# Macaron layer: routed experts, windowed sink attention, routed experts again

A Trainium2 kernel in raw Bass, and a series of changes to it. Each change is traced through the code, then its result is given.

The kernel runs a routed expert phase over 4096 tokens, then causal windowed attention with sink keys, then a second routed expert phase. Each engine has its own program, software-pipelined over batches of four 128-token tiles, and semaphores alone order the engines. PE scores each tile twice: `score` feeds the maxima on DVE, and `turned_score` adds onto the window mask from `masks` the scores with the negated maximum, carried in column `HD` of `qk`, before ACT takes the exponential. Pool rotates queries and keys into three rotating `qk` buffers, copies values into `vaug` and scatters rows to expert slots. Several PSUM banks are shared through `Bank.take`, which makes PE wait for the reader of a bank's previous contents, while counts in `vec_chain` and `pool_chain` order dependent instructions within DVE and Pool.

## The inputs

The reference program's inputs, by name, type and shape:

~~~text
L0_attn_x: float32 [8, 512, 128]
L0_attn_Wq: float32 [128, 128]
L0_attn_Wk: float32 [128, 64]
L0_attn_Wv: float32 [128, 64]
L0_attn_Wo: float32 [128, 128]
L0_attn_head_scales: float32 [8]
L0_attn_head_dirs: float32 [8, 3]
L0_ffn_gate_w: float32 [16, 128]
L0_ffn_w1: float32 [16, 128, 512]
L0_ffn_w2: float32 [16, 512, 128]
~~~

## The kernel

This version passes the check below. Parts that the changes do not touch are left out, as marked.

~~~python
from contextlib import ExitStack
import numpy as np
import concourse.bass as bass
from concourse import mybir
F32 = mybir.dt.float32
BF16 = mybir.dt.bfloat16
I32 = mybir.dt.int32
ALU = mybir.AluOpType
ACT = mybir.ActivationFunctionType
X = mybir.AxisListType.X
P = 128
B, T, D = 8, 512, 128
TOKENS = B * T
TILES = TOKENS // P
TB = T // P
H, KV, HD = 8, 4, 16
G = H // KV
SINKS = 4
E, FF = 16, 512
CAP = 320
PAIRS = E // 2
HALF = P // 2
PC = 2 * CAP // P
FC = FF // P
ROW = D + 4
MEAN, RSTD, WEIGHT, TOKEN = D, D + 1, D + 2, D + 3
NOWHERE = 8000.0
EPS = 1e-5
SCALE = 0.25
MASKED = -1e30
PAYS = 4
RG = P // KV
HEADS = H + KV
SINK_FROM = 2
ST = TB - SINK_FROM
# ... lines 36 to 85 left out
    def __init__(self, sem):
        self.sem, self.base, self.local, self.turn = sem, 0, 0, None
# ... lines 88 to 101 left out
    def take(self, eng, i, sem, reads, wait=lambda eng, s, value: eng.wait_ge(s, value)):
        if self.last is not None:
            s, value, at = self.last
            v = value(at if isinstance(at, int) == isinstance(i, int) else i - 1)
            if not isinstance(v, int) or v > 0:
                wait(eng, s, v)
        self.last = (sem, reads, i)
# ... lines 109 to 111 left out
def macaron(nc, x, Wq, Wk, Wv, Wo, head_scales, head_dirs, gate_w, w1, w2, out):
# ... lines 113 to 116 left out
    slots_d = [nc.dram_tensor(f"slots{i}", (E * CAP, ROW), F32, kind="Internal").ap() for i in range(2)]
    x1_d = nc.dram_tensor("x1", (TOKENS, D), F32, kind="Internal").ap()
# ... lines 119 to 126 left out
    with ctx:
        def sb(name, shape, dt=F32):
            return ctx.enter_context(nc.sbuf_tensor(name, shape, dt))
        def sem(name):
            return ctx.enter_context(nc.semaphore(name))
# ... lines 132 to 209 left out
        on = sb("on", [P, D])
        oT = sb("oT", [P, P])
        sc = [ctx.enter_context(nc.psum_tensor(f"sc{i}", [P, 2, 512], F32)) for i in range(2)]
        b4, b5, b6, b7 = (ctx.enter_context(nc.psum_tensor(f"b{i}", [P, 512], F32)) for i in (4, 5, 6, 7))
        hid = [sc[0][:, 0, 0:CAP], sc[0][:, 1, 0:CAP], sc[1][:, 0, 0:CAP], sc[1][:, 1, 0:CAP]]
        yps = [b6[:, 0:CAP], b7[:, 0:CAP]]
        b7s = b7[:, 2 * D:2 * D + H * SINKS]
        tables_in = sem("tables_in")
        weights_in = sem("weights_in")
        fresh_made = sem("fresh_made")
        fresh_out = [sem("fresh_out0"), sem("fresh_out1")]
        x_in = [sem("x_in0"), sem("x_in1")]
        x_copied = sem("x_copied")
# ... lines 223 to 267 left out
        a_ksink = sem("a_ksink")
        a_vs = sem("a_vs")
        a_vsink = sem("a_vsink")
        qk_turned = sem("qk_turned")
        qk_copied = sem("qk_copied")
        v_copied = sem("v_copied")
        s_ready = sem("s_ready")
        s_maxed = sem("s_maxed")
        sink_ready = sem("sink_ready")
        nm_ready = sem("nm_ready")
        qn_turned = sem("qn_turned")
        qn_copied = sem("qn_copied")
        sinks_cleared = sem("sinks_cleared")
# ... lines 281 to 292 left out
        N_WEIGHTS = 8
        def wait(eng, s, value):
            if not isinstance(value, int) or value > 0:
                eng.wait_ge(s, value)
        def wait_apart(eng, s, value):
            if isinstance(value, int):
                return wait(eng, s, value)
            value = eng.to_reg(value)
            eng.wait_ge(tables_in, 48)
            eng.wait_ge(s, value)
        def has(i, n):
            return not isinstance(i, int) or 0 <= i < n
        def sweep(eng, step, start, lo, hi, stop, counts=()):
            for i in range(start, lo):
                step(i)
# ... lines 308 to 313 left out
            for i in range(hi, stop):
                step(i)
        def sweep2(eng, step, start, lo, hi, stop, counts=()):
            for i in range(start, lo):
                step(i, i // 2, i % 2)
# ... lines 319 to 327 left out
        E_LO, E_HI = 1, PAIRS - 1
        E2_LO, E2_HI = 2, PAIRS - 2
        HALVES = (range(0, TB // 2), range(TB // 2, TB))
        LAST = 2 * B - 1
        def scattered_of(b):
            return scattered[b % PAYS], 16 * TB * ((B + b) // PAYS)
        def tiles(n, k):
            return xall[:, bass.ds(n, k), :]
        def rotate(v, link, u, bb):
            half, h = HD // 2, HEADS
            two = slice(2 * u, 2 * u + 2)
            v.tensor_tensor(roped[:, two], qkv[:, two], cos4[:, two].unsqueeze(2).to_broadcast([P, 2, h, HD]), ALU.mult)
            v.tensor_tensor(rtmp[:, two, :, 0:half], qkv[:, two, :, half:], sin4[:, two, 0:half].unsqueeze(2).to_broadcast([P, 2, h, half]), ALU.mult)
            link(v.tensor_tensor(rtmp[:, two, :, half:], qkv[:, two, :, 0:half], sin4[:, two, half:].unsqueeze(2).to_broadcast([P, 2, h, half]), ALU.mult))
            v.tensor_tensor(qk[bb % 3][:, two, :, 0:HD], roped[:, two], rtmp[:, two], ALU.add).then_inc(a_roped, 1)
        def sink_tile(b, t):
            return b * ST + t - SINK_FROM
        block = ctx.enter_context(nc.Block())
        @block.sync
        def _(sp):
            def load(b):
                wait(sp, x_in[b % 2], 16 * (b // 2))
# ... lines 350 to 364 left out
            for g in range(G):
                sp.dma_start(wqkv[:, KV * HD * g:KV * HD * (g + 1)].rearrange("p (j d) -> p j d", d=HD),
                             Wq.rearrange("p (j g d) -> p g j d", g=G, d=HD)[:, g]).then_inc(weights_in, 16)
            sp.dma_start(wqkv[:, D:D + KV * HD], Wk).then_inc(weights_in, 16)
            sp.dma_start(wqkv[:, D + KV * HD:2 * D], Wv).then_inc(weights_in, 16)
            sp.dma_start(wo[:, :], Wo).then_inc(weights_in, 16)
            for g in range(G):
# ... lines 372 to 381 left out
                def step(p):
                    g = p + g0
                    first_pair, last_pair = isinstance(p, int) and p == 0, isinstance(p, int) and p == PAIRS - 1
                    if not last_pair:
                        sp.wait_ge(rows_in, (g + 1) * 16)
                        sp.dma_start(rows[:, bass.ds(p + 1, 1)], slots_p[phase][bass.ds(p + 1, 1)].rearrange("a p c w -> p a c w")).then_inc(rows_in, 16)
                    if not first_pair:
                        sp.wait_ge(e_yps[1], g)
                        sp.dma_start(w2s[1][:], w2_e[bass.ds(p * 2 + 1, 1)].rearrange("e p c d -> (e p) c d")).then_inc(w2_in[1], 16)
                    if last_pair and phase == 1:
                        return
                    nxt = 0 if last_pair else p * 2 + 2
                    sp.wait_ge(e_hid, (g * 2 + 1) * FC)
                    sp.dma_start(w1s[0][:, :], w1[bass.ds(nxt, 1)].rearrange("e p f -> (e p) f")).then_inc(w1_in[0], 16)
                    sp.wait_ge(e_hid, (g * 2 + 2) * FC)
                    sp.dma_start(w1s[1][:, :], w1[bass.ds(nxt + 1, 1)].rearrange("e p f -> (e p) f")).then_inc(w1_in[1], 16)
                    sp.wait_ge(e_yps[0], g + 1)
                    sp.dma_start(w2s[0][:], w2_e[bass.ds(nxt, 1)].rearrange("e p c d -> (e p) c d")).then_inc(w2_in[0], 16)
# ... lines 400 to 419 left out
        def _(pe):
            mm, turn = nc.tensor.matmul, nc.tensor.transpose
            bank4, bank5, bank6, bank7 = Bank(), Bank(), Bank(), Bank()
            def warm(n, into=sc[1][:, 1, :]):
                for _ in range(n):
                    mm(into, identb, cht[:, 0:512], start=True, stop=True)
            pe.wait_ge(tables_in, 48)
            bank6.take(pe, 0, gw_copied, lambda i: 1)
            turn(b6[:, 0:E], gw[:, :], ident[0:E, 0:E]).then_inc(gw_turned, 1)
            def r_turn(g, i, g_of, bank, ps, normed, ts=range(TB)):
                bank.take(pe, i, r_xnT, lambda i: g_of(i) + 1)
                for t in ts:
                    pe.wait_ge(r_xn, normed + (t + 1))
                    last = turn(ps[:, P * t:P * (t + 1)], xn[:, t, :], ident)
                last.then_inc(r_turned, 1)
            def r_logit(g, i, g_of, bank, ps, ts=range(TB)):
                pe.wait_ge(r_xnT, g + 1)
                bank.take(pe, i, r_diff, lambda i: g_of(i) + 1)
                for t in ts:
                    last = mm(ps[:, E * t:E * (t + 1)], xnT[:, t, :], gwT[:, :], start=(t == ts[0]), stop=(t == ts[-1]), skip_group_check=True)
                last.then_inc(r_logits, 1)
            def r_ranks(g, i, g_of, bank, ps, ts=range(TB)):
                n = len(ts)
                pe.wait_ge(r_onehot, g + 1)
                if bank is not None:
                    bank.take(pe, i, r_based, lambda i: g_of(i) + 1)
                mm(ps[:, 0:n * E], tab16["upto"], onehot[:, ts[0]:ts[0] + n].rearrange("p t e -> p (t e)"), start=True, stop=False, skip_group_check=True)
                for t in range(n):
                    last = mm(ps[:, E * (t + 1):E * (n + 1)].rearrange("p (t e) -> p t e", e=E), tab16["ones"],
                              onehot[:, ts[0] + t:ts[0] + t + 1, :].to_broadcast([P, n - t, E]), start=False, stop=(t == n - 1), skip_group_check=True)
                last.then_inc(r_rank, 1)
# ... lines 451 to 459 left out
            def experts(phase):
                g0 = PAIRS * phase
                def turn_in(p):
                    g = p + g0
                    wait(pe, e_rows, (max(g - 2, g0) if isinstance(p, int) else g - 2) * PC)
                    for c in range(PC):
                        pe.wait_ge(e_xn, g * PC + (c + 1))
# ... lines 467 to 496 left out
                def step(p):
                    if has(p, PAIRS):
                        up(p, 0)
                    if has(p - 1, PAIRS):
                        down(p - 1, 1)
                    if has(p, PAIRS):
                        up(p, 1)
                    if has(p + 1, PAIRS):
                        turn_in(p + 1)
                        if isinstance(p, int) and p == -1:
                            warm(3)
                    elif has(p, PAIRS):
                        turn_back(p - 1)
                    if has(p, PAIRS):
                        down(p, 0)
                    if has(p - 1, PAIRS) and not (isinstance(p, int) and p == PAIRS - 1):
                        turn_back(p - 1)
# ... lines 514 to 528 left out
            warm(8)
            def a_turn(bb, b):
                bank6.take(pe, b, a_xnT, lambda b: b + 4)
                for t in range(TB):
                    pe.wait_ge(a_xn, bb * TB + (t + 1))
                    last = turn(b6[:, P * t:P * (t + 1)], an[:, t, :], ident)
                last.then_inc(a_turned, 1)
# ... lines 536 to 548 left out
            def turn_qn(n, t, b):
                pe.wait_ge(nm_ready, n + 1)
                bank6.take(pe, b, qn_copied, lambda b: b * TB + t + 1)
                for g in range(G):
                    last = turn(b6[:, P * g:P * (g + 1)], qk[b % 3][:, t, KV * g:KV * (g + 1), :].rearrange("p h c -> p (h c)"), ident)
                last.then_inc(qn_turned, 1)
            def masks(n, t, h, maxed):
                wait(pe, s_maxed, maxed)
                lo = 0 if t else 1
                table = tab16["turned_window1" if t == 1 else "turned_window"].rearrange("p (b q) -> p b q", b=2)
                for jj in range(2):
                    bank = sc[h][:, jj, :].rearrange("p (b g q) -> p b g q", b=2, g=G)
                    mm(bank[:, lo:], identb, table[:, lo:].unsqueeze(2).to_broadcast([P, 2 - lo, G, P]),
                       start=True, stop=False, skip_group_check=True)
            def score(t, j, g):
                lo = 0 if t else P
                rows_j = slice(RG * j, RG * j + HD)
                bank = sc[j // 2][:, j % 2, :].rearrange("p (g k) -> p g k", g=G)
                return mm(bank[:, g, lo:2 * P], qkT[rows_j, t, P * g:P * (g + 1)],
                          qkT[rows_j, t - 1:t + 1, G * P:] if t else qkT[rows_j, t, G * P:],
                          start=(g == 0), stop=(g == G - 1), skip_group_check=True)
            def turned_score(t, j, kb):
                rows_j = slice(RG * j, RG * j + HD + 1)
                bank = sc[j // 2][:, j % 2, :].rearrange("p (b g q) -> p b g q", b=2, g=G)
                return mm(bank[:, kb], qkT[rows_j, t - 1 + kb, G * P:], qnT[t % 2][rows_j], start=False, stop=(kb == 1), skip_group_check=True)
            def both_scores(c, tc, k, t, h):
                fresh_half, old_half = has(c, TILES), has(k, TILES)
                if old_half:
                    pe.wait_ge(qn_copied, k + 1)
                    masks(k, t, 1 - h, c * 2 + h if fresh_half else c * 2)
                if fresh_half:
                    pe.wait_ge(qk_copied, c + 1)
                    if c == 1:
                        pe.wait_ge(s_maxed, 1 + h)
                    wait(pe, st_exp, c * 2 - 3 + h)
                for i in range(2):
                    for jj in range(2):
                        if fresh_half:
                            last_s = score(tc, 2 * h + jj, i)
                            if i and jj:
                                last_s.then_inc(s_ready, 1)
                    for jj in range(2):
                        if old_half and (i or t):
                            last_t = turned_score(t, 2 * (1 - h) + jj, i)
                            if i and jj:
                                last_t.then_inc(st_ready, 1)
# ... lines 595 to 601 left out
            def turned_sinks(k, t, b):
                pe.wait_ge(qn_copied, k + 1)
                bank4.take(pe, b, ps_exp, lambda b: sink_tile(b, t) + 1)
                mm(b4[:, 0:G * P], ksinkb[:, :, :].rearrange("p j s -> p (j s)"), qnT[t % 2][:].rearrange("p g q -> p (g q)"), start=True, stop=True).then_inc(ps_ready, 1)
            def sink_values(b):
                bank7.take(pe, b, a_vsink, lambda b: b + 1)
                pe.wait_ge(v_copied, b * TB + 1)
                mm(b7[:, 0:P], tab["repeat"][0:SINKS, :],
                   vaug[0:SINKS, 0].rearrange("p j c -> p (j c)"), start=True, stop=True).then_inc(a_vs, 1)
            def values(n, t):
                pe.wait_ge(v_copied, n + 1)
                wait(pe, u_copied, n)
                wait(pe, o_normed, n)
                pe.wait_ge(st_exp, n * 2 + 2)
                first = 0 if t else 1
                for kb in range(first, 2):
                    for j in range(KV):
                        last = mm(b5[2 * HD * j:2 * HD * (j + 1), 0:G * P], vaug[:, t - 1 + kb, j, :],
                                  probs[t % 2][:, j, kb].rearrange("p g q -> p (g q)"),
                                  start=(kb == first), stop=(t < SINK_FROM and kb == 1), skip_group_check=True)
                if t < SINK_FROM:
                    last.then_inc(pv_ready, 1)
            def sink_product(t, bb):
                pe.wait_ge(ps_exp, sink_tile(bb, t) + 1)
                pe.wait_ge(a_vsink, bb + 1)
                mm(b5[:, 0:G * P], vsink[bb % 2][:, :], psT[t % 2][:, :], start=False, stop=True, skip_group_check=True).then_inc(pv_ready, 1)
            def turn_sums(n):
                pe.wait_ge(u_copied, n + 1)
                for g in range(G):
                    last = turn(b5[:, P * (G + g):P * (G + g + 1)], ou[:, g, :], ident)
                last.then_inc(u_turned, 1)
            def turn_out(n, b, d, t=0):
                pe.wait_ge(o_normed, n + 1)
                if t >= SINK_FROM:
                    pe.wait_ge(o_copied, n)
                else:
                    bank4.take(pe, b, o_copied, lambda b: b * TB + d + 1)
                turn(b4[:, 3 * P:4 * P], on[:, :], ident).then_inc(o_turned, 1)
            def project(n, b, d):
                pe.wait_ge(o_copied, n + 1)
                bank7.take(pe, b, x_added, lambda b: b * TB + d + 1)
                mm(b7[:, 0:D], oT[:, :], wo[:, :], start=True, stop=True).then_inc(wo_ready, 1)
            def step(b):
                for t in range(TB):
# ... lines 646 to 675 left out
                    if t < 2 and has(b + 2, B):
                        a_project(b + 2, b, t)
                        if t == 1 and b == -2:
                            warm(5)
                    if has(e, TILES) and te >= SINK_FROM:
                        sink_product(te, be)
                    if has(f, TILES):
                        project(f, b, t - 2)
                    if t == 3 and has(b - 1, B):
                        r_turn(b - 1 + B, b, lambda i: i - 1 + B, bank4, b4, (b - 1 + B) * TB)
            def closing():
                full, late = LAST - 1, (LAST, LAST + 1)
                both_scores(TILES, 0, TILES - 1, TB - 1, 0)
                r_logit(full, B, lambda i: full, bank7, b7)
                turn_sums(TILES - 2)
                values(TILES - 1, TB - 1)
                sink_product(TB - 1, B - 1)
                turned, logits, ranks = sc[1][:, 0, :], sc[0][:, 0, :], sc[0][:, 1, :]
                bank_t, bank_l, bank_r = Bank(), Bank(), Bank()
                r_ranks(full, B, lambda i: full, bank_r, ranks)
                turn_out(TILES - 2, B, -2)
                r_turn(late[0], B, lambda i: late[0], bank_t, turned, LAST * TB, HALVES[0])
                project(TILES - 2, B, -2)
                turn_sums(TILES - 1)
                r_logit(late[0], B, lambda i: late[0], bank_l, logits, HALVES[0])
                turn_out(TILES - 1, B, -1)
                project(TILES - 1, B, -1)
                r_ranks(late[0], B, lambda i: late[0], bank_r, ranks, HALVES[0])
                warm(6, b5[:, :])
                r_turn(late[1], B, lambda i: late[1], bank_t, turned, LAST * TB, HALVES[1])
                warm(2, b5[:, :])
                r_logit(late[1], B, lambda i: late[1], bank_l, logits, HALVES[1])
                r_ranks(late[1], B, lambda i: late[1], bank_r, ranks, HALVES[1])
            for b in range(-3, B):
                step(b)
            closing()
            pe.wait_ge(st_exp, 2 * TILES)
            pe.wait_ge(u_copied, TILES)
            bank4.drain(pe, 0)
            bank6.drain(pe, 0)
# ... lines 716 to 718 left out
        def _(act):
            act.wait_ge(gw_turned, 1)
            nc.scalar.copy(gwT[:, :], b6[:, 0:E]).then_inc(gw_copied, 1)
            def normalise(n0, dst, r, nb, done, which=range(TB)):
                for t in which:
                    nc.scalar.activation(dst[:, t, :], tiles(n0 + t, 1).rearrange("p a d -> p (a d)"), ACT.Identity,
                                         scale=r[:, t:t + 1], bias=nb[:, t:t + 1]).then_inc(done, 1)
            def r_norm_wait(g):
                wait_apart(act, r_turned, min(g, LAST))
                wait_apart(act, r_shift, g + 1)
            def r_copy(g, ps=b4, ts=range(TB)):
                act.wait_ge(r_turned, g + 1)
                wait(act, r_logits, min(g, LAST))
                nc.scalar.copy(xnT[:, ts[0]:ts[-1] + 1].rearrange("p t c -> p (t c)"), ps[:, P * ts[0]:P * (ts[-1] + 1)]).then_inc(r_xnT, 1)
            def r_exps(g, ts=range(TB)):
                act.wait_ge(r_diff, g + 1)
                some = slice(ts[0], ts[-1] + 1)
                nc.scalar.activation(lexp[:, some].rearrange("p t e -> p (t e)"), ldiff[:, some].rearrange("p t e -> p (t e)"), ACT.Exp).then_inc(r_exp, 1)
            def r_pay(b, ts=range(TB)):
                act.wait_ge(*scattered_of(b))
                nc.scalar.copy(pay[b % PAYS][:, ts[0]:ts[-1] + 1, 0:D], tiles(b * TB + ts[0], len(ts))).then_inc(r_payx, 1)
# ... lines 740 to 765 left out
                def step(p):
                    if has(p, PAIRS):
                        gelus(p, 0)
                    if has(p - 1, PAIRS):
                        y_copy(p - 1, 1)
                    if has(p, PAIRS):
                        gelus(p, 1)
                        y_copy(p, 0)
# ... lines 774 to 777 left out
            def a_norm_wait(bb):
                wait_apart(act, a_turned, bb)
                wait_apart(act, a_shift, bb + 1)
            def qkv_copy(bb, half):
# ... lines 782 to 785 left out
                nc.scalar.copy(vall[:, bass.ds(bb * TB + 2 * half, 2)].rearrange("p u k d -> p u (k d)"),
                               b6[:, :].rearrange("p (u c) -> p u c", u=2)[:, :, D + KV * HD:]).then_inc(a_qkv_copied, 1)
            def sums_copy(f):
                act.wait_ge(pv_ready, f + 1)
                wait(act, u_turned, f)
                nc.scalar.copy(ou[:].rearrange("p g q -> p (g q)"), b5[:, 0:G * P]).then_inc(u_copied, 1)
            def out_copy(f):
                act.wait_ge(o_turned, f + 1)
                wait(act, wo_ready, f)
                nc.scalar.copy(oT[:, :], b4[:, 3 * P:4 * P]).then_inc(o_copied, 1)
            def qk_copy(d, td):
                act.wait_ge(qk_turned, d + 1)
                nc.scalar.copy(qkT[:, td, :], b4[:, 0:3 * P]).then_inc(qk_copied, 1)
            def qn_copy(k, t):
                act.wait_ge(qn_turned, k + 1)
                nc.scalar.copy(qnT[t % 2][:].rearrange("p g q -> p (g q)"), b6[:, 0:G * P]).then_inc(qn_copied, 1)
            def exps(k, t, h):
                act.wait_ge(st_ready, k * 2 + h + 1)
                wait(act, pv_ready, k - 1)
                if t:
                    nc.scalar.activation(probs[t % 2][:, 2 * h:2 * h + 2].rearrange("p j b g q -> p j (b g q)"),
                                         sc[h][:], ACT.Exp).then_inc(st_exp, 1)
                else:
                    nc.scalar.activation(probs[0][:, 2 * h:2 * h + 2, 1].rearrange("p j g q -> p j (g q)"),
                                         sc[h][:, :, G * P:2 * G * P], ACT.Exp).then_inc(st_exp, 1)
            def sink_exps(k, t, b):
                act.wait_ge(ps_ready, sink_tile(b, t) + 1)
                wait(act, pv_ready, k - 1)
                nc.scalar.activation(psT[t % 2][:, :], b4[:, 0:G * P], ACT.Exp).then_inc(ps_exp, 1)
            def anT_copy(bb):
                act.wait_ge(a_turned, bb + 1)
                wait(act, a_qkv, bb * 2)
                nc.scalar.copy(anT[:].rearrange("p t c -> p (t c)"), b6[:, :]).then_inc(a_xnT, 1)
            def step(b):
                for t in range(TB):
                    k = b * TB + t
                    d, e, f = k + 2, k - 1, k - 2
                    td, te = (t + 2) % TB, (t - 1) % TB
                    if has(f, TILES):
                        sums_copy(f)
                    if t == 0 and has(b - 2, B):
                        r_copy(b - 2 + B)
                    if has(e, TILES):
                        exps(e, te, 1)
                    if has(k, TILES):
                        qn_copy(k, t)
                    if has(d, TILES):
                        qk_copy(d, td)
                    if t == 1 and has(b + 3, B) and b > -2:
                        a_norm_wait(b + 3)
                        normalise((b + 3) * TB, an, arstd, anbias, a_xn, (0, 1))
                    if t == 3 and has(b - 1, B):
                        r_norm_wait(b - 1 + B)
                        normalise((b - 1) * TB, xn, rstd[0], nbias, r_xn, (0, 1))
                    if has(k, TILES):
                        exps(k, t, 0)
                    if has(f, TILES):
                        out_copy(f)
                    if has(k, TILES) and t >= SINK_FROM:
                        sink_exps(k, t, b)
                    if t == 2 and has(b + 3, B):
                        anT_copy(b + 3)
                    if t < 2 and has(b + 2, B):
                        qkv_copy(b + 2, t)
                    if t == 1 and has(b + 3, B):
                        if b <= -2:
                            a_norm_wait(b + 3)
                            normalise((b + 3) * TB, an, arstd, anbias, a_xn, (0, 1))
                        normalise((b + 3) * TB, an, arstd, anbias, a_xn, (2, 3))
                    if t == 3 and has(b - 1, B):
                        normalise((b - 1) * TB, xn, rstd[0], nbias, r_xn, (2, 3))
                    if t == 0 and has(b - 2, B):
                        r_exps(b - 2 + B)
                        r_pay(b - 2)
            def closing():
                turned = sc[1][:, 0, :]
                sums_copy(TILES - 2)
                r_copy(LAST - 1)
                exps(TILES - 1, TB - 1, 1)
                r_exps(LAST - 1)
                r_pay(B - 2)
                r_norm_wait(LAST)
                normalise((B - 1) * TB, xn, rstd[1], nbias, r_xn, HALVES[0])
                out_copy(TILES - 2)
                r_copy(LAST, turned, HALVES[0])
                sums_copy(TILES - 1)
                out_copy(TILES - 1)
                r_exps(LAST, HALVES[0])
                r_pay(B - 1, HALVES[0])
                r_norm_wait(LAST + 1)
                normalise((B - 1) * TB, xn, rstd[1], nbias, r_xn, HALVES[1])
                r_copy(LAST + 1, turned, HALVES[1])
                r_exps(LAST + 1, HALVES[1])
                r_pay(B - 1, HALVES[1])
# ... lines 880 to 884 left out
        def _(dve):
            v = nc.vector
            chain = Count(vec_chain)
            def link(ins, wait=wait):
                ins.then_inc(vec_chain, 1)
                wait(dve, vec_chain, chain.up())
            def mark(ins):
                ins.then_inc(vec_chain, 1)
                return chain.up()
            def need(value):
                wait(dve, vec_chain, value)
            def fresh_ranks():
                v.tensor_copy(base[:, :], tab["base"])
                link(v.tensor_copy(tok_now[:, :], tab["token"]))
            def means(n0, st, m, ve, done, ts=range(TB)):
# ... lines 900 to 905 left out
                link(ins)
                v.tensor_scalar(ve[:, some], m[:, some, 1], EPS, None, ALU.add).then_inc(done, 1)
            def shift(m, r, nb, done, ts=range(TB)):
                some = slice(ts[0], ts[-1] + 1)
                v.scalar_tensor_tensor(nb[:, some], m[:, some, 0], -1.0, r[:, some], ALU.mult, ALU.mult).then_inc(done, 1)
            def r_shift_of(g, s, ts=range(TB)):
                dve.wait_ge(r_rstd, g + 1)
                wait(dve, r_xn, min(g, LAST) * TB)
                shift(mv[s], rstd[s], nbias, r_shift, ts)
            def r_route(g, s, n, before, ps, ts=range(TB)):
# ... lines 916 to 919 left out
                need(largest)
                v.tensor_tensor(ldiff[:, some], logits, lmax[:, some].unsqueeze(2).to_broadcast([P, n_ts, E]), ALU.subtract).then_inc(r_diff, 1)
                dve.wait_ge(r_diff, g + 1)
                candidates = mark(v.scalar_tensor_tensor(cand[:, some], ldiff[:, some], 0.0, tab["descend"].unsqueeze(1).to_broadcast([P, n_ts, E]), ALU.is_equal, ALU.mult))
                need(candidates)
                chosen = mark(v.tensor_reduce(first[:, some], cand[:, some], X, ALU.max))
                need(chosen)
                v.tensor_tensor(onehot[:, some], cand[:, some], first[:, some].unsqueeze(2).to_broadcast([P, n_ts, E]), ALU.is_equal).then_inc(r_onehot, 1)
                wait(dve, scattered[s], before)
                v.tensor_copy(pay[s][:, some, MEAN], mv[n][:, some, 0])
                v.tensor_copy(pay[s][:, some, RSTD], rstd[n][:, some])
                v.tensor_copy(pay[s][:, some, TOKEN], tok_now[:, some])
                v.tensor_scalar(tok_now[:, some], tok_now[:, some], float(T), None, ALU.add)
            def r_places(g, ps=b7, ts=range(TB)):
                n_ts, some = len(ts), slice(ts[0], ts[-1] + 1)
                dve.wait_ge(r_rank, g + 1)
                link(v.tensor_tensor(place[:, some], ps[:, 0:n_ts * E].rearrange("p (t e) -> p t e", e=E),
                                     base[:, :].unsqueeze(1).to_broadcast([P, n_ts, E]), ALU.add))
                v.tensor_tensor(base[:, :], ps[:, n_ts * E:(n_ts + 1) * E], base[:, :], ALU.add).then_inc(r_based, 1)
            def r_slot(g, s, ts=range(TB)):
                some = slice(ts[0], ts[-1] + 1)
                v.tensor_tensor(place[:, some], place[:, some], onehot[:, some], ALU.mult)
                dve.wait_ge(r_exp, g + 1)
                summed = mark(v.tensor_reduce(lsum[:, some], lexp[:, some], X, ALU.add))
                v.tensor_scalar(limit[:, some], first[:, some], -float(CAP), float((E + 1) * CAP), ALU.mult, ALU.add)
                need(summed)
                slotted = mark(v.tensor_reduce(slot[:, some], place[:, some], X, ALU.add))
                doubled = mark(v.tensor_scalar(lsum[:, some], lsum[:, some], 2.0, None, ALU.mult))
                need(slotted)
                link(v.tensor_tensor(valid[:, some], slot[:, some], limit[:, some], ALU.is_lt))
                v.reciprocal(pay[s][:, some, WEIGHT], lsum[:, some])
                link(v.scalar_tensor_tensor(slot[:, some], slot[:, some], NOWHERE, valid[:, some], ALU.subtract, ALU.mult))
                v.tensor_scalar(slot_i[s][:, some], slot[:, some], NOWHERE, None, ALU.add).then_inc(r_slots, 1)
            def r_place(g, s, ps=b7, ts=range(TB)):
                r_places(g, ps, ts)
                r_slot(g, s, ts)
# ... lines 956 to 977 left out
            def experts(phase):
                g0 = PAIRS * phase
                def norm(p):
# ... lines 981 to 983 left out
                    for c in range(PC):
                        r = rows[:, bass.ds(p, 1), c, :].rearrange("p a w -> p (a w)")
                        v.tensor_scalar(en[:, c, :], r[:, 0:D], r[:, MEAN:MEAN + 1], r[:, RSTD:RSTD + 1], ALU.subtract, ALU.mult).then_inc(e_xn, 1)
                def copy_in(p):
                    g = p + g0
                    dve.wait_ge(e_turned, g + 1)
                    wait(dve, e_hid, g * (2 * FC))
                    v.tensor_copy(enT[:, 0:4, :].rearrange("p c q -> p (c q)"), b4[:, :])
                    v.tensor_copy(enT[:, 4, :], b5[:, 0:P]).then_inc(e_xT, 1)
                def add_back(p, u, before):
                    g = p + g0
# ... lines 995 to 1001 left out
                def step(p, j, u):
                    if has(p + 1, PAIRS):
                        norm(p + 1)
                        copy_in(p + 1)
                    if has(p - 1, PAIRS):
                        add_back(p - 1, (u + 1) % 2, j + (u - 1) + g0 // 2)
# ... lines 1008 to 1076 left out
            def step(b):
                for t in range(TB):
                    k = b * TB + t
                    c, f = k + 1, k - 2
                    tc = (t + 1) % TB
                    if t == 0 and has(b + 3, B):
                        dve.wait_ge(a_rstd, b + 4)
                        shift(amv, arstd, anbias, a_shift)
                    if has(c, TILES):
                        maxima(c, tc, 0)
                    if t == 3 and b == -2:
                        dve.wait_ge(a_qkv_copied, 2)
                        rotate(v, link, 1, 0)
                    if has(f, TILES):
                        output(f)
                    if t == 0 and has(b, B):
                        sink_rows_of(b)
                        sink_keys(b)
                    if t == 1 and has(b - 2, B):
                        r_places(b - 2 + B)
                    if t == 3 and has(b - 1, B):
                        r_shift_of(b - 1 + B, 0)
                    if t == 3 and has(b + 2, B):
                        bend(b + 2)
                    if t == 2 and has(b - 1, B):
                        dve.wait_ge(x_added, b * TB)
                        dve.wait_ge(r_xn, (b - 1 + B) * TB)
                        means((b - 1) * TB, stats, mv[0], veps[0], r_var)
                    if has(c, TILES):
                        maxima(c, tc, 1)
                        least(c, tc, b + (t + 1) // TB)
                    if t == 1 and has(b - 2, B):
                        r_slot(b - 2 + B, (b - 2) % PAYS)
                    if t == 3 and has(b + 4, B):
                        a_means(b + 4)
                    if t == 0 and has(b - 2, B):
                        r_route(b - 2 + B, (b - 2) % PAYS, 0, scattered_of(b - 2)[1], b7)
                    if has(f, TILES):
                        add(f)
                if b == B - 1:
                    r_means_half(0)
            def closing():
                logits, ranks = sc[0][:, 0, :], sc[0][:, 1, :]
                r_route(LAST - 1, (B - 2) % PAYS, 0, scattered_of(B - 2)[1], b7)
                r_shift_of(LAST, 1, HALVES[0])
                output(TILES - 2)
                r_place(LAST - 1, (B - 2) % PAYS, ranks)
                add(TILES - 2)
                output(TILES - 1)
                r_route(LAST, (B - 1) % PAYS, 1, scattered_of(B - 1)[1], logits, ts=HALVES[0])
                add(TILES - 1)
                r_means_half(1)
                r_place(LAST, (B - 1) % PAYS, ranks, HALVES[0])
                r_shift_of(LAST + 1, 1, HALVES[1])
                r_route(LAST + 1, (B - 1) % PAYS, 1, scattered_of(B - 1)[1], logits, ts=HALVES[1])
                r_place(LAST + 1, (B - 1) % PAYS, ranks, HALVES[1])
# ... lines 1133 to 1138 left out
        def _(pool):
            gp = nc.gpsimd
            chain = Count(pool_chain)
            def link(ins):
                ins.then_inc(pool_chain, 1)
                pool.wait_ge(pool_chain, chain.up())
            gp.memset(fresh[:, :, 0:TOKEN], 0.0).then_inc(fresh_made, 1)
            gp.memset(fresh[:, :, TOKEN], NOWHERE).then_inc(fresh_made, 1)
            link(gp.memset(nhalf[:], -0.5))
            gp.memset(vaug[:, :, :, HD:2 * HD], 1.0)
            for i in range(3):
                link(gp.memset(qk[i][:, :, :, HD:], 0.0))
                link(gp.memset(qk[i][:, :, H:, HD:HD + 1], 1.0))
            gp.memset(ksinkb[:], 0.0).then_inc(sinks_cleared, 1)
            def rstds(g, ve, r, var, done):
                pool.wait_ge(var, g + 1)
                gp.tensor_tensor(r[:, :], ve[:, :], nhalf[:, 0], ALU.pow).then_inc(done, 1)
            def rstds_of_two(g):
                pool.wait_ge(r_var, g + 2)
                gp.tensor_tensor(rstd_b[:, g:g + 2], veps_b[:, g:g + 2], nhalf[:], ALU.pow).then_inc(r_rstd, 2)
            def scatter(g, s, phase, which=range(TB)):
                wait_apart(pool, r_slots, g + 1)
                wait_apart(pool, r_payx, g + 1)
                for t in which:
                    gp.indirect_dma_start(out=slots_d[phase], out_offset=bass.IndirectOffsetOnAxis(ap=slot_i[s][:, t:t + 1], axis=0),
                                          in_=pay[s][:, t, :], in_offset=None, bounds_check=E * CAP - 1, oob_is_err=False).then_inc(scattered[s], 16)
            for k in range(3):
                rstds(k, veps[k], rstd[k], r_var, r_rstd)
            pool.wait_ge(fresh_out[0], 16 * PAIRS)
            for k in range(B):
                scatter(k, k % PAYS, 0)
# ... lines 1170 to 1173 left out
            def experts(phase):
                g0 = PAIRS * phase
                to = out_rows if phase else x1_d
                def step(p, j, u):
                    for c in range(PC):
                        wait_apart(pool, e_rows, (p + g0) * PC + (c + 1))
                        gp.indirect_dma_start(out=to, out_offset=bass.IndirectOffsetOnAxis(ap=ytok[u][:, c:c + 1], axis=0),
                                              in_=yrow[u][:, c, :], in_offset=None, bounds_check=TOKENS - 1, oob_is_err=False).then_inc(e_scattered[u], 16)
                sweep2(pool, step, 0, E2_LO, E2_HI, PAIRS)
            pool.wait_ge(x_copied, 16)
            experts(0)
            def rope(bb, u):
                wait(pool, a_bent, bb)
                wait(pool, qn_turned, (bb - 2) * TB)
                if not u or bb:
                    pool.wait_ge(a_qkv_copied, bb * 2 + u + 1)
                    rotate(gp, link, u, bb)
            def step(b):
                for t in range(TB):
                    k = b * TB + t
                    d = k + 2
                    if t < 3 and 0 <= b - 3:
                        scatter(b - 3 + B, (b - 3) % PAYS, 1, (t + 1,))
                    if t == 3 and isinstance(b, int) and b == 1:
                        pool.wait_ge(fresh_out[1], 16 * PAIRS)
                    if t == 2 and has(b - 1, B):
                        rstds(b - 1 + B, veps[0], rstd[0], r_var, r_rstd)
                    if t == 3 and has(b + 4, B):
                        rstds(b + 4, aveps, arstd, a_var, a_rstd)
                    if t == 1 and has(b + 2, B):
                        wait(pool, nm_ready, k + 2)
                        rope(b + 2, 0)
                    if t == 2 and has(b + 2, B):
                        wait(pool, nm_ready, k + 2)
                        rope(b + 2, 1)
                    if t == 3 and has(b - 2, B):
                        scatter(b - 2 + B, (b - 2) % PAYS, 1, (0,) if b < B - 1 else range(TB))
                    if has(d, TILES):
                        pool.wait_ge(a_qkv_copied, (b + (t + 2) // TB) * 2 + 2)
                        wait(pool, pv_ready, k)
                        gp.tensor_copy(vaug[:, (t + 2) % TB, :, 0:HD], vall[:, bass.ds(d, 1)].rearrange("p a k d -> p (a k) d")).then_inc(v_copied, 1)
            def rstds_of_half(h):
                ts = HALVES[h]
                pool.wait_ge(r_var, LAST + h + 1)
                gp.tensor_tensor(rstd[1][:, ts[0]:ts[-1] + 1], veps[1][:, ts[0]:ts[-1] + 1], nhalf[:, 0, ts[0]:ts[-1] + 1], ALU.pow).then_inc(r_rstd, 1)
            def closing():
                rstds_of_half(0)
                scatter(LAST - 1, (B - 2) % PAYS, 1, (0, 1, 2))
                rstds_of_half(1)
                scatter(LAST - 1, (B - 2) % PAYS, 1, (3,))
                for h in range(2):
                    scatter(LAST + h, (B - 1) % PAYS, 1, HALVES[h])
# ... lines 1226 to 1228 left out
            closing()
            pool.wait_ge(out_written, 16 * B)
            experts(1)
_INS = ["L0_attn_x", "L0_attn_Wq", "L0_attn_Wk", "L0_attn_Wv", "L0_attn_Wo", "L0_attn_head_scales", "L0_attn_head_dirs",
        "L0_ffn_gate_w", "L0_ffn_w1", "L0_ffn_w2"]
def kernel(**inputs):
# ... lines 1235 to 1240 left out
    for name in _INS:
        a = _np.ascontiguousarray(inputs[name])
        arrays[f"in_{name}"] = a
        args.append(nc.dram_tensor(f"in_{name}", a.shape, _mybir.dt.from_np(a.dtype), kind="ExternalInput").ap())
    out = nc.dram_tensor("out", (B, T, D), F32, kind="ExternalOutput").ap()
# ... lines 1246 to 1249 left out
~~~

## The check

Each version is built for the chip and then run in the instruction-level simulator with its race detector on. The run must end, and the outputs must be finite and agree with the reference within bounds. A version can fail by a data race (a PSUM bank conflict among them), a semaphore race, a deadlock, NaN or inf, wrong values, a read of memory that it has not written, or a refusal by the build. The simulator fills memory that was never written with NaN and refuses most reads of bytes that still belong to an earlier tile.

## Change 1, to the kernel above

~~~diff
--- before.py
+++ after.py
@@ -213,7 +213,7 @@
         b4, b5, b6, b7 = (ctx.enter_context(nc.psum_tensor(f"b{i}", [P, 512], F32)) for i in (4, 5, 6, 7))
         hid = [sc[0][:, 0, 0:CAP], sc[0][:, 1, 0:CAP], sc[1][:, 0, 0:CAP], sc[1][:, 1, 0:CAP]]
         yps = [b6[:, 0:CAP], b7[:, 0:CAP]]
-        b7s = b7[:, 2 * D:2 * D + H * SINKS]
+        b7r, b7s, b7v = b7[:, D:2 * D], b7[:, 2 * D:2 * D + H * SINKS], b7[:, 3 * D:4 * D]
         tables_in = sem("tables_in")
         weights_in = sem("weights_in")
         fresh_made = sem("fresh_made")
@@ -271,6 +271,7 @@
         qk_turned = sem("qk_turned")
         qk_copied = sem("qk_copied")
         v_copied = sem("v_copied")
+        m_written = sem("m_written")
         s_ready = sem("s_ready")
         s_maxed = sem("s_maxed")
         sink_ready = sem("sink_ready")
@@ -336,6 +337,7 @@
         def rotate(v, link, u, bb):
             half, h = HD // 2, HEADS
             two = slice(2 * u, 2 * u + 2)
+            v.memset(qk[bb % 3][:, two, 0:H, HD:HD + 1], 0.0)
             v.tensor_tensor(roped[:, two], qkv[:, two], cos4[:, two].unsqueeze(2).to_broadcast([P, 2, h, HD]), ALU.mult)
             v.tensor_tensor(rtmp[:, two, :, 0:half], qkv[:, two, :, half:], sin4[:, two, 0:half].unsqueeze(2).to_broadcast([P, 2, h, half]), ALU.mult)
             link(v.tensor_tensor(rtmp[:, two, :, half:], qkv[:, two, :, 0:half], sin4[:, two, half:].unsqueeze(2).to_broadcast([P, 2, h, half]), ALU.mult))
~~~

The change names two more slices of `b7`, allocates a semaphore `m_written`, and makes `rotate` first clear column `HD` of the query heads in `qk`. Two things are to be checked: whether the `memset` comes after `turn_qn` has read the previous batch in that `qk` buffer, and whether the `memset` that DVE issues is ordered after Pool's opening memsets of `qk`.

Buffer `qk[bb % 3]` last served batch `bb - 3`, whose last tile is `(bb - 2) * TB - 1`. `turn_qn` raises `qn_turned` once per tile, and `rope` runs `wait(pool, qn_turned, (bb - 2) * TB)` before `rotate`. All four turns of the old batch are therefore complete when Pool clears column `HD`. Batches 0 to 2 have no predecessor in their buffer. The clear stands ahead of the add that makes the queries, and a tile's `nm_ready` follows scores of those queries, so a new maximum is not wiped. `score` reads only `HD` rows per head, so the zero alters no score.

DVE rotates once, `rotate(v, link, 1, 0)` at `b == -2`, `t == 3`. For batch 0 it had already passed `dve.wait_ge(a_rstd, b + 4)`, a wait for 1. `rstds` raises `a_rstd` on Pool behind the opening memsets of `qk`, and Pool waited for each of those through `link`. The clear of `qk[0][:, 2:4]` thus follows them. `m_written` and the new `b7` slices have no user.

Verdict: it passes the check.

Result: the version passed the check.

## Change 2, to the kernel above

~~~diff
--- before.py
+++ after.py
@@ -679,33 +679,42 @@
                             warm(5)
                     if has(e, TILES) and te >= SINK_FROM:
                         sink_product(te, be)
-                    if has(f, TILES):
-                        project(f, b, t - 2)
+                    if t == 2 and has(b + 3, B):
+                        a_turn(b + 3, b)
+                        if b < -1:
+                            warm(2 if b == -3 else 5)
                     if t == 3 and has(b - 1, B):
-                        r_turn(b - 1 + B, b, lambda i: i - 1 + B, bank4, b4, (b - 1 + B) * TB)
+                        r_turn(b - 1 + B, b, lambda i: i - 1 + B, bank6, b6, (b - 1 + B) * TB)
             def closing():
                 full, late = LAST - 1, (LAST, LAST + 1)
+                turned, logits, ranks = sc[1][:, 0, :], sc[0][:, 0, :], sc[0][:, 1, :]
+                bank_t, bank_l, bank_r = Bank(), Bank(), Bank()
                 both_scores(TILES, 0, TILES - 1, TB - 1, 0)
-                r_logit(full, B, lambda i: full, bank7, b7)
+                project(TILES - 3, B, -3)
                 turn_sums(TILES - 2)
+                pe.wait_ge(st_exp, 2 * TILES - 1)
+                r_logit(full, B, lambda i: full, bank_l, logits)
+                turn_out(TILES - 2, B, -2)
                 values(TILES - 1, TB - 1)
                 sink_product(TB - 1, B - 1)
-                turned, logits, ranks = sc[1][:, 0, :], sc[0][:, 0, :], sc[0][:, 1, :]
-                bank_t, bank_l, bank_r = Bank(), Bank(), Bank()
-                r_ranks(full, B, lambda i: full, bank_r, ranks)
-                turn_out(TILES - 2, B, -2)
-                r_turn(late[0], B, lambda i: late[0], bank_t, turned, LAST * TB, HALVES[0])
                 project(TILES - 2, B, -2)
                 turn_sums(TILES - 1)
+                r_ranks(full, B, lambda i: full, bank_r, ranks)
+                warm(1)
+                turn_out(TILES - 1, B, -1)
+                warm(2)
+                r_turn(late[0], B, lambda i: late[0], bank_t, turned, LAST * TB, HALVES[0])
+                project(TILES - 1, B, -1)
+                warm(1)
                 r_logit(late[0], B, lambda i: late[0], bank_l, logits, HALVES[0])
-                turn_out(TILES - 1, B, -1)
-                project(TILES - 1, B, -1)
+                warm(8)
                 r_ranks(late[0], B, lambda i: late[0], bank_r, ranks, HALVES[0])
-                warm(6, b5[:, :])
                 r_turn(late[1], B, lambda i: late[1], bank_t, turned, LAST * TB, HALVES[1])
-                warm(2, b5[:, :])
+                warm(2)
                 r_logit(late[1], B, lambda i: late[1], bank_l, logits, HALVES[1])
+                warm(8)
                 r_ranks(late[1], B, lambda i: late[1], bank_r, ranks, HALVES[1])
+                warm(16)
             for b in range(-3, B):
                 step(b)
             closing()
@@ -824,7 +833,7 @@
                     if has(f, TILES):
                         sums_copy(f)
                     if t == 0 and has(b - 2, B):
-                        r_copy(b - 2 + B)
+                        r_copy(b - 2 + B, b6)
                     if has(e, TILES):
                         exps(e, te, 1)
                     if has(k, TILES):
@@ -839,6 +848,8 @@
                         normalise((b - 1) * TB, xn, rstd[0], nbias, r_xn, (0, 1))
                     if has(k, TILES):
                         exps(k, t, 0)
+                    if t == 3 and has(b - 1, B):
+                        normalise((b - 1) * TB, xn, rstd[0], nbias, r_xn, (2, 3))
                     if has(f, TILES):
                         out_copy(f)
                     if has(k, TILES) and t >= SINK_FROM:
@@ -852,8 +863,6 @@
                             a_norm_wait(b + 3)
                             normalise((b + 3) * TB, an, arstd, anbias, a_xn, (0, 1))
                         normalise((b + 3) * TB, an, arstd, anbias, a_xn, (2, 3))
-                    if t == 3 and has(b - 1, B):
-                        normalise((b - 1) * TB, xn, rstd[0], nbias, r_xn, (2, 3))
                     if t == 0 and has(b - 2, B):
                         r_exps(b - 2 + B)
                         r_pay(b - 2)
~~~

The change removes `project` from the shown part of PE's `step`, adds `a_turn` there, moves the routing transpose to `b6`, and reorders `closing` and `normalise`. Two things are to be checked: whether `project` still runs once for every tile, so that `wo_ready` reaches each count waited for, and whether `a_turn` runs once per batch, with `a_turned` and `bank6` matching their readers.

The deleted `project(f, b, t - 2)` served tiles 0 to `TILES - 3`, and `closing` the last two. Now only `closing` calls it, three times. `out_copy(1)` waits for `wo_ready` at 1 inside ACT's `step`, before PE can reach `closing`. That circle is real, but `out_copy(1)` stands only at `b == 0`, `t == 3`.

`a_turn` raises `a_turned` once, and `anT_copy(bb)` waits for `bb + 1`. The printed kernel defines `a_turn` without calling it, so its call for each batch stands in PE lines that the diff leaves alone, and the added call makes two. In `step(-3)` the second `a_turn(0, -3)` waits for `a_xnT` at 1 and raises `a_turned` to 2.

In `step(-2)` ACT issues four `normalise` tiles, then `anT_copy(1)`. That copy needs `a_turned` at 2, already reached, and `a_qkv` at 2, so it reads `b6` without waiting for `a_turn(1, -2)`. PE starts that turn on `a_xn` at 5, the first of the four tiles, and waits for `a_xnT` at 2 only at the bank's next use. PE writes `b6` unordered against ACT's read: a bank collision, which the hardware does not arbitrate.

Verdict: it fails with a data race.

Result: the version failed with a data race.

~~~text
PsumBankConflict: PSUM bank conflict (core 0): PE WRITE(b6) and the earlier Activation READ(b6) both use PSUM bank 6, partitions 0-31, and nothing orders them: the earlier instruction is Activation instruction #153 and engine PE is only synchronized with Activation instructions through #149. Two engines may not access one 2048-byte PSUM bank within the same 32-partition quadrant at the same time, reads included and whether or not their bytes overlap (here partitions 0-127 on Activation and 0-127 on PE): the bank is one single-ported RAM per partition and the hardware does not arbitrate. On trn2 the NEFF runs to completion and NRT reports TRAINIUM_NC_ERROR_TYPE_PSUM_COLLISION (NRT_EXEC_COMPLETED_WITH_ERR, code 1004), a colliding read can return corrupted data and a colliding Activation or DVE write is mostly dropped; measured for every pairing of a PE write, an Activation read or write and a DVE read or write in one block, clean across quadrants and across banks. Order the two with a semaphore wait, or put them on different banks. (neuron-cc's scheduler fences such pairs, in a pass concourse does not run; Tile serializes the accesses to each PSUM bank.)
[cut]
~~~

## Change 3, to the kernel above

~~~diff
--- before.py
+++ after.py
@@ -271,6 +271,7 @@
         qk_turned = sem("qk_turned")
         qk_copied = sem("qk_copied")
         v_copied = sem("v_copied")
+        p_masked = sem("p_masked")
         s_ready = sem("s_ready")
         s_maxed = sem("s_maxed")
         sink_ready = sem("sink_ready")
@@ -336,6 +337,7 @@
         def rotate(v, link, u, bb):
             half, h = HD // 2, HEADS
             two = slice(2 * u, 2 * u + 2)
+            v.memset(qk[bb % 3][:, two, 0:H, HD:HD + 1], 0.0)
             v.tensor_tensor(roped[:, two], qkv[:, two], cos4[:, two].unsqueeze(2).to_broadcast([P, 2, h, HD]), ALU.mult)
             v.tensor_tensor(rtmp[:, two, :, 0:half], qkv[:, two, :, half:], sin4[:, two, 0:half].unsqueeze(2).to_broadcast([P, 2, h, half]), ALU.mult)
             link(v.tensor_tensor(rtmp[:, two, :, half:], qkv[:, two, :, 0:half], sin4[:, two, half:].unsqueeze(2).to_broadcast([P, 2, h, half]), ALU.mult))
@@ -562,13 +564,13 @@
                        start=True, stop=False, skip_group_check=True)
             def score(t, j, g):
                 lo = 0 if t else P
-                rows_j = slice(RG * j, RG * j + HD)
+                rows_j = slice(RG * j, RG * (j + 1))
                 bank = sc[j // 2][:, j % 2, :].rearrange("p (g k) -> p g k", g=G)
                 return mm(bank[:, g, lo:2 * P], qkT[rows_j, t, P * g:P * (g + 1)],
                           qkT[rows_j, t - 1:t + 1, G * P:] if t else qkT[rows_j, t, G * P:],
                           start=(g == 0), stop=(g == G - 1), skip_group_check=True)
             def turned_score(t, j, kb):
-                rows_j = slice(RG * j, RG * j + HD + 1)
+                rows_j = slice(RG * j, RG * (j + 1))
                 bank = sc[j // 2][:, j % 2, :].rearrange("p (b g q) -> p b g q", b=2, g=G)
                 return mm(bank[:, kb], qkT[rows_j, t - 1 + kb, G * P:], qnT[t % 2][rows_j], start=False, stop=(kb == 1), skip_group_check=True)
             def both_scores(c, tc, k, t, h):
~~~

The change adds a semaphore `p_masked`, clears column `HD` of the query heads at the start of `rotate`, and widens `rows_j` to all `RG` rows in `score` and `turned_score`. Two things are to be checked: whether column `HD` of `qk` is zero when each tile is turned for `score`, and whether the rows of `qkT` and `qnT` past `HD` add nothing to `turned_score`.

Pool's opening memsets clear `qk[i][:, :, :, HD:]`, columns 16 to 31 of every head, then set column 16 of the key heads to 1.0. For queries column 16 later carries the negated maximum, which `turn_qn` awaits through `nm_ready`; batch 3 would find batch 0's values there. `rope` first waits for `qn_turned` at `(bb - 2) * TB`, every turn of batch `bb - 3`, and `rotate` then clears the column ahead of the add that makes the queries. DVE does the same for tiles 2 and 3 of batch 0. A tile's maximum follows its own `score`, so the column is still 0 when the tile is turned for it. In `score` row 16 gives 0 times 1 and rows 17 to 31 give 0 times 0.

`turned_score` already took `HD + 1` = 17 rows, the maximum included. The new rows 17 to 31 come from columns that keep the opening zeros, since `rotate` writes `0:HD` and `HD:HD + 1`. `qk_copy` and `qn_copy` fill all 128 rows, four heads of 32, so no unwritten row is read and each added product is 0.

Verdict: it passes the check.

Result: the version passed the check.

## Change 4, to the kernel above

~~~diff
--- before.py
+++ after.py
@@ -860,7 +860,6 @@
             def closing():
                 turned = sc[1][:, 0, :]
                 sums_copy(TILES - 2)
-                r_copy(LAST - 1)
                 exps(TILES - 1, TB - 1, 1)
                 r_exps(LAST - 1)
                 r_pay(B - 2)
@@ -938,11 +937,11 @@
                 v.tensor_tensor(base[:, :], ps[:, n_ts * E:(n_ts + 1) * E], base[:, :], ALU.add).then_inc(r_based, 1)
             def r_slot(g, s, ts=range(TB)):
                 some = slice(ts[0], ts[-1] + 1)
-                v.tensor_tensor(place[:, some], place[:, some], onehot[:, some], ALU.mult)
+                own = mark(v.tensor_tensor(place[:, some], place[:, some], onehot[:, some], ALU.mult))
                 dve.wait_ge(r_exp, g + 1)
-                summed = mark(v.tensor_reduce(lsum[:, some], lexp[:, some], X, ALU.add))
+                mark(v.tensor_reduce(lsum[:, some], lexp[:, some], X, ALU.add))
                 v.tensor_scalar(limit[:, some], first[:, some], -float(CAP), float((E + 1) * CAP), ALU.mult, ALU.add)
-                need(summed)
+                need(own)
                 slotted = mark(v.tensor_reduce(slot[:, some], place[:, some], X, ALU.add))
                 doubled = mark(v.tensor_scalar(lsum[:, some], lsum[:, some], 2.0, None, ALU.mult))
                 need(slotted)
~~~

The change removes `r_copy(LAST - 1)` from ACT's `closing`, and makes `r_slot` wait on its `place` product instead of on the `lsum` reduction. Two things are to be checked: whether `r_xnT` still reaches the count that `r_logit(full, ...)` waits for, with `xnT` filled, and whether the `lsum` reduction is complete before the instruction marked `doubled` reads `lsum`.

`r_logit(full, ...)` has `full` = 14 and waits for `r_xnT` at 15. ACT's `step` ends with `r_copy(13)`, the fourteenth count, and the removed line gave the fifteenth. ACT's next `r_copy` stands behind `r_exps(LAST - 1)`, which waits for `r_diff` at 15. That count comes from DVE's `r_route(LAST - 1, ...)`, whose logits PE has not made. The circle closes, but only in `closing`, after every batch.

`r_slot` runs from the first routed batch on, so its fault is met first. If `own` is `vec_chain` count c, the reduction into `lsum` raises c + 1 and its mark is dropped. The `limit` instruction follows, then `need(own)`, which waits for c, then the reduction into `slot`, and then the instruction marked `doubled` reads `lsum`, ahead of `need(slotted)`. DVE has waited through c only, so nothing orders that read after the write of `lsum`.

By the Trainium skill (VectorE: DVE Perf Modes) one intervening DVE instruction removed the stale read when measured. Two stand here, so this fault breaks the simulator's rule without harming a chip.

Verdict: it fails with a data race.

Result: the version failed with a data race.

~~~text
RaceCondition: Single-core race (core 0)
READ(lsum) without proper synchronization with prior op WRITE(lsum) which is DVE instruction #45, but this READ is only synchronized with DVE instructions through #44.
Prior Instruction I-4495 : DVE TensorReduce wait:S[r_exp]>=1 out=[dt.float32@lsum_set:[[4, 128], [1, 4]]] in=[dt.float32@lexp_set:[[64, 128], [16, 4], [1, 16]]] op=AluOpType.add axis=AxisListType.X  update:S[vec_chain]++1
Current Instruction I-4499 : DVE TensorScalarPtr out=[dt.float32@lsum_set:[[4, 128], [1, 4]]] in=[dt.float32@lsum_set:[[4, 128], [1, 4]], 2] op0=AluOpType.mult reverse0=False op1=AluOpType.bypass reverse1=False apply_transpose=False is_tensor_scalar_addr=False is_scalar_tensor_tensor=False is_tensor_tensor_scan=False negate_second_output=False  update:S[vec_chain]++1
~~~

## Change 5, to the kernel above

~~~diff
--- before.py
+++ after.py
@@ -938,11 +938,11 @@
                 v.tensor_tensor(base[:, :], ps[:, n_ts * E:(n_ts + 1) * E], base[:, :], ALU.add).then_inc(r_based, 1)
             def r_slot(g, s, ts=range(TB)):
                 some = slice(ts[0], ts[-1] + 1)
-                v.tensor_tensor(place[:, some], place[:, some], onehot[:, some], ALU.mult)
+                own = mark(v.tensor_tensor(place[:, some], place[:, some], onehot[:, some], ALU.mult))
                 dve.wait_ge(r_exp, g + 1)
-                summed = mark(v.tensor_reduce(lsum[:, some], lexp[:, some], X, ALU.add))
+                mark(v.tensor_reduce(lsum[:, some], lexp[:, some], X, ALU.add))
                 v.tensor_scalar(limit[:, some], first[:, some], -float(CAP), float((E + 1) * CAP), ALU.mult, ALU.add)
-                need(summed)
+                need(own)
                 slotted = mark(v.tensor_reduce(slot[:, some], place[:, some], X, ALU.add))
                 doubled = mark(v.tensor_scalar(lsum[:, some], lsum[:, some], 2.0, None, ALU.mult))
                 need(slotted)
~~~

The change makes `r_slot` mark its `place` product and wait on that mark, instead of on the mark of the `lsum` reduction, before reducing `place` into `slot`. Two things are to be checked: whether the `lsum` reduction is complete before the instruction marked `doubled` reads `lsum`, and whether `need(own)` makes `place` complete before the reduction into `slot` reads it.

Let `own` be `vec_chain` count c. The reduction of `lexp` into `lsum` is issued after it and raises c + 1, but the value that `mark` returns is thrown away. Next comes the `limit` instruction, with no count, and then `need(own)` waits for c. The reduction into `slot`, count c + 2, follows. Then the instruction marked `doubled` reads and rewrites `lsum`. The next wait, `need(slotted)`, for c + 2, stands after it. At the read DVE has waited through c, one short of the `lsum` reduction, and `dve.wait_ge(r_exp, g + 1)` concerns ACT's `lexp` alone.

The product into `place` carries count c itself, and `need(own)` stands before the reduction that reads `place`. That pair is ordered.

The unordered read of `lsum` is therefore a data race, from the first routed batch. By the Trainium skill (VectorE: DVE Perf Modes) a single intervening DVE instruction removed such a stale read when measured, and two intervene here, so it is the simulator's rule that is broken and not a chip that is harmed.

Verdict: it fails with a data race.

Result: the version failed with a data race.

~~~text
RaceCondition: Single-core race (core 0)
READ(lsum) without proper synchronization with prior op WRITE(lsum) which is DVE instruction #45, but this READ is only synchronized with DVE instructions through #44.
Prior Instruction I-4498 : DVE TensorReduce wait:S[r_exp]>=1 out=[dt.float32@lsum_set:[[4, 128], [1, 4]]] in=[dt.float32@lexp_set:[[64, 128], [16, 4], [1, 16]]] op=AluOpType.add axis=AxisListType.X  update:S[vec_chain]++1
Current Instruction I-4502 : DVE TensorScalarPtr out=[dt.float32@lsum_set:[[4, 128], [1, 4]]] in=[dt.float32@lsum_set:[[4, 128], [1, 4]], 2] op0=AluOpType.mult reverse0=False op1=AluOpType.bypass reverse1=False apply_transpose=False is_tensor_scalar_addr=False is_scalar_tensor_tensor=False is_tensor_tensor_scan=False negate_second_output=False  update:S[vec_chain]++1
~~~
